# A change to a kernel

A Trainium2 kernel in raw Bass for eight cores. Each change is traced through the code before it is run; then its result is given, and at the end why.

## The inputs

From the reference program:

~~~python
kernel_name = 'mk_seq_postln_d1_jaxref_1024_2b0b7f'
~~~

The reference program's inputs, by name, type and shape, before any split over the cores:

~~~text
L0_attn_x: float32 [4, 4096, 1024]
L0_attn_W_in: float32 [1024, 3072]
L0_attn_b_in: float32 [3072]
L0_attn_k0: float32 [1, 1024, 128]
L0_attn_k1: float32 [1, 1024, 128]
L0_attn_gamma: float32 [1024]
L0_attn_beta: float32 [1024]
L0_attn_W_out: float32 [1024, 1024]
L0_attn_b_out: float32 [1024]
L0_ffn_norm1_w: float32 [1024]
L0_ffn_w1: float32 [4096, 1024]
L0_ffn_act_scale: float32 [1]
L0_ffn_act_bias: float32 [1]
L0_ffn_norm2_w: float32 [4096]
L0_ffn_w2: float32 [1024, 4096]
~~~

## The kernel

This version passes the check below. Parts that the changes do not touch are left out, as marked.

~~~python
import numpy as np
import ml_dtypes
import concourse.bass as bass
import concourse.mybir as mybir
from concourse.bass_utils import run_bass_kernel_spmd
F32 = mybir.dt.float32
BF16 = mybir.dt.bfloat16
F16 = mybir.dt.float16
F8 = mybir.dt.float8e4
OP = mybir.AluOpType
ACT = mybir.ActivationFunctionType
AX = mybir.AxisListType.X
BFnp = ml_dtypes.bfloat16
D = 1024
# ... lines 15 to 18 left out
NHALO = 2
NT = 16
NALL = NHALO + NT
NWELEM = float(HID * D)
LEAD = 8
# ... lines 24 to 49 left out
def build_nc():
# ... lines 51 to 54 left out
    x_halo = din("x_halo", [NHALO * TILE, D])
    hm = din("hm", [128, NHALO])
# ... lines 57 to 59 left out
    gamma_t = din("gamma_t", [128, 8])
    beta_t = din("beta_t", [128, 8])
    W_out = din("W_out", [D, D])
    b_out = din("b_out", [1, D])
    nw1_r = din("nw1_r", [1, D])
    w1_t = din("w1_t", [D, HID])
    as_i = din("as_i", [1, 1])
    ab_i = din("ab_i", [1, 1])
    nw2_r = din("nw2_r", [1, HID])
    w2_t = din("w2_t", [HID, D])
    phase_d = din("c_phase", [128, 896], BF16)
    out_d = nc.dram_tensor("out", [NT * TILE, D], F32, kind="ExternalOutput").ap()
    sc_w2 = nc.dram_tensor("sc_w2", [128, 16 * D], F8, kind="Internal").ap()
    sc_nw2 = nc.dram_tensor("sc_nw2", [1, HID], BF16, kind="Internal").ap()
    sc_xp = nc.dram_tensor("sc_xp", [NT * TILE, D], BF16, kind="Internal").ap()
    ar = Arena(nc)
# ... lines 76 to 82 stand in the diff
    beta_s = A("beta_s", [128, 8], F32)
    cc = A("cc", [128, 4], F32)
    asab = A("asab", [128, 2], F32)
    wsum = [A(f"wsum{i}", [128, 32], F32) for i in range(2)]
    wq = [A(f"wq{i}", [128, 4], F32) for i in range(2)]
    ln = {p: A("ln" + p, [128, 5 * NALL], F32) for p in "12"}
    stat = A("stat", [128, 8 * NT], F32)
    ch = A("ch", [128, 8 * 2 * NT], F32)
    mv3 = A("mv3", [128, 8 * NT], F32)
    bnst = A("bnst", [128, 24], F32)
# ... lines 93 to 98 left out
    Wg = [A(f"Wg{g}", [128, 8 * D], BF16) for g in range(3)]
# ... lines 100 to 102 left out
    Ktab = [[A(f"K{k}{n}", [128, D], BF16) for n in "CI"] for k in range(2)]
# ... lines 104 to 117 left out
    Pb = [A(f"Pb{i}", [128, D], BF16) for i in range(4)]
    y2 = A("y2", [128, D], BF16)
    y2T = A("y2T", [128, D], BF16)
    xpo = A("xpo", [128, D], BF16)
    lnj = A("lnj", [128, D], F8)
    kept_w = [A(f"kept{i}", [128, D], F8) for i in range(2)]
    o_stg = ar.cur
    stg = [A(f"stg{i}", [128, 1024], F32) for i in range(5)]
    ar.cur = o_wq1
    xr_head = [A(f"xrh{i}", [128, D], F32) for i in range(3)]
    v_head = [A(f"vh{i}", [128, D], BF16) for i in range(5)]
    xnT_head = [A(f"xnTh{i}", [128, D], BF16) for i in range(5)]
# ... lines 130 to 135 stand in the diff
    orow_in = A("orow_in", [1, D], BF16)
    ar.cur = o_wg
    wq2a = A("wq2a", [128, 16 * D], F8)
    wq2b = A("wq2b", [128, 16 * D], F8)
    t2f = [A(f"t2f{i}", [128, D], F32) for i in range(4)]
    ar.cur = o_kt
    r1s = [A(f"r1s{i}", [128, D], F32) for i in range(2)]
    ar.cur = o_rows
    nw1r = A("nw1r", [128, D], BF16)
    xpsq = A("xpsq", [128, D], BF16)
# ... lines 146 to 148 left out
    t1 = A("t1", [128, D], F32)
# ... lines 150 to 164 left out
    def xnT_b(j):
        return xnT_head[j] if j < 5 else xnT_own[(j - 5) % 4]
    from contextlib import ExitStack
    ctx = ExitStack()
    ps = [ctx.enter_context(nc.psum_tensor(f"ps{i}", [128, 1024], F32)) for i in range(4)]
    psT = [p.bitcast(BF16) for p in ps]
    def sem(name):
        return ctx.enter_context(nc.semaphore(name))
    def sems(name, n):
        return [sem(f"{name}{i}") for i in range(n)]
    from concourse.hw_specs import get_activation_tables
    sin_set = exp_set = None
    for _i, _funcs in enumerate(get_activation_tables(nc.m.arch).values()):
        fs = set(_funcs)
        if sin_set is None and ACT.Sin in fs:
            sin_set = _i
        if exp_set is None and {ACT.Identity, ACT.Square, ACT.Relu, ACT.Abs, ACT.Sign,
                                ACT.Ln, ACT.Exp}.issubset(fs):
            exp_set = _i
# ... lines 184 to 195 stand in the diff
    wq2b_in = sem("wq2b_in")
    ident_in, xpo_out = sem("ident_in"), sem("xpo_out")
    nw1_in, nw2_in, nw2_kept = sem("nw1_in"), sem("nw2_in"), sem("nw2_kept")
    xp_in = sems("xp_in", 3)
    out_done = sems("out_done", 2)
    row_mm, filt_mm, v_mm, x1_mm, x2_mm = (sem(n) for n in (
        "row_mm", "filt_mm", "v_mm", "x1_mm", "x2_mm"))
    f1_mm, i1_mm, f2_mm, i2_mm, o_mm, mean_mm, up_mm, down_mm = (sem(n) for n in (
        "f1_mm", "i1_mm", "f2_mm", "i2_mm", "o_mm", "mean_mm", "up_mm", "down_mm"))
    xn_turn, y2_turn, xq1_turn, xq2_turn = (sem(n) for n in (
# ... lines 206 to 211 stand in the diff
    t1_set, am1_set, m1_set, q1_set, xq1_set = (sem(n) for n in (
        "t1_set", "am1_set", "m1_set", "q1_set", "xq1_set"))
    t2_set, am2_set, acc_set, m2_set, q2_set, xq2_set = (sem(n) for n in (
        "t2_set", "am2_set", "acc_set", "m2_set", "q2_set", "xq2_set"))
    add_set, bn_set, mv_set = (sem(n) for n in ("add_set", "bn_set", "mv_set"))
    xnh_set, xnTh_set = sem("xnh_set"), sem("xnTh_set")
    sin_done, st1_set, st2_set, job_done, w2a_done = (sem(n) for n in (
        "sin_done", "st1_set", "st2_set", "job_done", "w2a_done"))
    sq1_set, rs1_set, relu_set, relu2_set, sq2_set, rs2_set = (sem(n) for n in (
        "sq1_set", "rs1_set", "relu_set", "relu2_set", "sq2_set", "rs2_set"))
    xnT_set, y2T_set, xq1T_set, xq2T_set = (sem(n) for n in (
        "xnT_set", "y2T_set", "xq1T_set", "xq2T_set"))
    st3_set, on_set = sem("st3_set"), sem("on_set")
    ones_set, xn_set, xg_set, xadd_set, xpo_set, h_set = (sem(n) for n in (
        "ones_set", "xn_set", "xg_set", "xadd_set", "xpo_set", "h_set"))
    rounded, w2_rounded = (sem(n) for n in ("rounded", "w2_rounded"))
# ... lines 228 to 233 left out
    def kept(k):
        return kept_out[k % 2], 16 * ((k - 96) // 2 + 1)
    mean_step = {8: 0, 13: 1}
    def w_piece(w, n):
        if w == 0:
            c, dc = divmod(n, 8)
            return (w1_t[dc * 128:(dc + 1) * 128, c * 1024:(c + 1) * 1024],
                    wq1[:, dc * HID + c * 1024:dc * HID + (c + 1) * 1024])
        return (w2_t[n * 128:(n + 1) * 128, :],
                (wq2a, wq2b)[n // 16][:, (n % 16) * D:(n % 16 + 1) * D])
# ... lines 244 to 254 stand in the diff
        ring += [("f2re", i - 1), ("f2im", i - 1)] if i >= 3 else []
        ring += [("o", i - 2)] if i >= 4 else []
        ring += [("x2", i - 1)] if i >= 3 else []
        ring += [("mean", mean_step[i])] if i in mean_step else []
        ring += [("t1", i + 2)] if LEAD <= i + 2 < NALL else []
        ring += [("i2", i - 1)] if i >= 3 else []
    ring += [("f2re", 17), ("f2im", 17), ("t3", 0), ("x2", 17), ("t2", 16), ("up", 0), ("i2", 17),
# ... lines 262 to 273 stand in the diff
        }[kind]
    def up_slot(t, c):
        return slot["up", c] if t == 0 else c % 2
    def down_slot(t):
        return 2 if t < NT - 1 else 0
    turns = []
    for _t in range(1, NT):
        turns += [(_t - 1, 0), (_t - 1, 1), (_t - 1, 2), (_t - 1, 3)]
        turns += [(_t + 1, None)] if _t + 1 < NT else []
    turns += [(NT - 1, c) for c in range(4)]
    def turn_half(t, c):
        return psT[3][:, D * (turns.index((t, c)) % 2):D * (turns.index((t, c)) % 2) + D]
    def xn_ready(j):
        return (xnh_set, j + 1) if j < LEAD else (xn_set, j - LEAD + 1)
    def xnT_ready(j):
        return (xnTh_set, j + 1) if j < LEAD else (xnT_set, j - LEAD + 1)
# ... lines 290 to 293 left out
    def lncol(pre, j, k):
        return ln[pre][:, 5 * j + k:5 * j + k + 1]
    def col(buf, n, t, i):
        return buf[:, n * t + i:n * t + i + 1]
    def xsrc(j):
        return x_halo[j * TILE:(j + 1) * TILE, :] if j < NHALO else \
            x_own[(j - NHALO) * TILE:(j - NHALO + 1) * TILE, :]
    def tensor_program(e):
        def pair(kind, j):
            n = ring.index((kind, j))
# ... lines 304 to 318 stand in the diff
            e.wait_ge(sin_done, 1)
            for n in range(2):
                i = pair("filt", 2 * k + n)
                for h in range(2):
                    mm = e.matmul(half(i, h), sine[:, n * 128:(n + 1) * 128],
                                  kT[k][:, h * 512:(h + 1) * 512], start=True, stop=True)
                mm.then_inc(filt_mm, 1)
        def project(kind, j, g, done):
            i = pair(kind, j)
            for h in range(2):
                for c in range(8):
                    mm = e.matmul(half(i, h), xnT_b(j)[:, c * 128:(c + 1) * 128],
                                  Wg[g][:, c * D + h * 512:c * D + (h + 1) * 512],
                                  start=(c == 0), stop=(c == 7))
            mm.then_inc(done, 1)
        def turn(half_ps, src, done):
            for c in range(8):
                mm = e.transpose(half_ps[:, c * 128:(c + 1) * 128],
                                 src[:, c * 128:(c + 1) * 128], ident[:])
            mm.then_inc(done, 1)
        def turn_xn(j):
            i = pair("t1", j)
# ... lines 341 to 343 left out
            turn(psT[i][:, 0:D], xn[j % 2], xn_turn)
        def turn_y2(j):
            i = pair("t2", j)
            e.wait_ge(y2_set, j - 1)
            turn(psT[i][:, 0:D], y2, y2_turn)
# ... lines 349 to 355 left out
        def turn_xq1(t):
            if t < 2:
                half_ps = psT[pair("t3", t)][:, 0:D]
            else:
                half_ps = turn_half(t, None)
                turn_free(t, None)
            e.wait_ge(xq1_set, t + 1)
            turn(half_ps, xq1, xq1_turn)
        def turn_xq2(t, c):
            turn_free(t, c)
            e.wait_ge(xq2_set, 4 * t + c + 1)
# ... lines 367 to 382 stand in the diff
                i = pair(kind, j)
                for h in range(2):
                    s = slice(h * 512, (h + 1) * 512)
                    e.matmul(half(i, h), wf[a], prev[:, s], start=True, stop=False)
                    mm = e.matmul(half(i, h), wf[b], cur[:, s], start=False, stop=True)
# ... lines 388 to 394 stand in the diff
            transform("f1re", "f1im", j, v_b(j - 1), v_b(j), f1_mm)
        def forward2(j):
            e.wait_ge(y1_set, j)
# ... lines 398 to 409 stand in the diff
            if j == NHALO:
                e.wait_ge(wo_in, 128)
            e.wait_ge(y2T_set, j - 1)
            for h in range(2):
                for c in range(8):
                    mm = e.matmul(half(i, h), y2T[:, c * 128:(c + 1) * 128],
                                  Wo[:, c * D + h * 512:c * D + (h + 1) * 512],
                                  start=(c == 0), stop=(c == 7))
            mm.then_inc(o_mm, 1)
        def mean(w):
            i = pair("mean", w)
            e.wait_ge(tot_set, w + 1)
            e.matmul(ps[i][:, 0:1], ones_sq[:], wq[w][:, 0:1], start=True,
                     stop=True).then_inc(mean_mm, 1)
        def up(t, c):
            u = 4 * t + c
            if t == 0:
                i = pair("up", c)
# ... lines 428 to 434 left out
            for h in range(2):
                for dc in range(8):
                    o = dc * HID + c * 1024 + h * 512
                    mm = e.matmul(half(i, h), xq1T[t % 2][:, dc * 128:(dc + 1) * 128],
                                  wq1[:, o:o + 512], start=(dc == 0), stop=(dc == 7))
            mm.then_inc(up_mm, 1)
        def down(t, c):
            i = down_slot(t)
            if c == 0:
                if t == 0:
                    e.wait_ge(*read_out(*ring_tail[2]))
                elif t < NT - 1:
# ... lines 447 to 451 left out
            elif t == 0 and c == 2:
                e.wait_ge(wq2b_in, 32)
            e.wait_ge(xq2T_set, 4 * t + c + 1)
            for h in range(2):
                for q in range(8):
                    n = c * 8 + q
                    o = (n % 16) * D + h * 512
                    mm = e.matmul(half(i, h), xq2T[c][:, q * 128:(q + 1) * 128],
                                  (wq2a, wq2b)[n // 16][:, o:o + 512],
                                  start=(c == 0 and q == 0), stop=(c == 3 and q == 7),
                                  skip_group_check=True)
            mm.then_inc(down_mm, 1)
        filters(0)
# ... lines 465 to 496 stand in the diff
                project_out(i - 2)
            if i >= 3:
                proj_x2(i - 1)
            if i in mean_step:
                mean(mean_step[i])
# ... lines 502 to 514 stand in the diff
        up(0, 2)
        turn_xq1(1)
        up(0, 3)
        project_out(17)
        for t in range(1, NT):
            up(t, 0)
            up(t, 1)
            turn_xq2(t - 1, 0)
            turn_xq2(t - 1, 1)
# ... lines 524 to 538 left out
        down(NT - 1, 0)
        turn_xq2(NT - 1, 2)
        down(NT - 1, 1)
        turn_xq2(NT - 1, 3)
        down(NT - 1, 2)
        down(NT - 1, 3)
    def vector_program(e):
        for i, val in enumerate((1e-5, 1e-8, -MAGIC)):
            e.memset(cc[:, i:i + 1], val).then_inc(cc_set, 1)
# ... lines 548 to 560 stand in the diff
                e.tensor_scalar(Ktab[k][n][:], ps[slot["filt", 2 * k + n]][:], 1.0, None,
                                OP.mult)._wait_ge(filt_mm, 2 * k + n + 1).then_inc(k_set, 1)
        def normalise(j):
            if j >= 2:
                e.wait_ge(xn_turn, j - 1)
# ... lines 566 to 582 stand in the diff
                e.tensor_scalar(v_b(j)[:], v_b(j)[:], hm_s[:, j:j + 1], None, OP.mult)._wait_ge(
                    v_raw, j + 1).then_inc(v_set, 1)
        def eval_x1(j):
# ... lines 586 to 597 stand in the diff
            if j > NHALO:
                e.wait_ge(o_mm, j - 2)
            e.tensor_scalar(y2T[:], psT[slot["t2", j]][:, 0:D], 1.0, None, OP.mult)._wait_ge(
# ... lines 601 to 610 stand in the diff
            elif j < 4:
                e.wait_ge(i1_mm, j - 1)
            else:
                e.wait_ge(i2_mm, j - 3)
            products(0, j)
        def products2(j):
            if j < 17:
                e.wait_ge(i1_mm, j + 1)
            else:
                e.wait_ge(i2_mm, 15)
            products(1, j)
        def gate1(j):
            if j >= 4:
                e.wait_ge(f2_mm, 2 * (j - 3))
            e.wait_ge(x1_set, j)
            e.tensor_tensor(y1[j % 3][:], ps[slot["i1", j]][:], x1_b[:], OP.mult)._wait_ge(
                i1_mm, j).then_inc(y1_set, 1)
        def gate2(j):
            if j > NHALO:
                e.wait_ge(y2_turn, j - 2)
            e.wait_ge(x2_set, j - 1)
            e.tensor_tensor(y2[:], ps[slot["i2", j]][:], x2_b[:], OP.mult)._wait_ge(
                i2_mm, j - 1).then_inc(y2_set, 1)
        def residual(j):
            b = xr_b(j)
            e.wait_ge(xadd_set, j - 1)
            e.scalar_tensor_tensor(b[:], b[:], 2.0, ps[slot["o", j]][:], OP.mult,
                                   OP.add)._wait_ge(o_mm, j - 1).then_inc(r_set, 1)
# ... lines 639 to 641 left out
        def mean_b(w):
            i = slot["mean", w]
            e.tensor_scalar(wq[w][:, 2:3], ps[i][:, 0:1], 1.0 / NWELEM, 1e-5, OP.mult,
# ... lines 645 to 647 left out
            e.tensor_scalar(wq[w][:, 3:4], wq[w][:, 2:3], -1.0, None,
                            OP.mult).then_inc(scale_set, 1)
        n16 = [0]
        chain_n = [0]
        def round_to(dst, src, m_col, ready, k, qs, ds):
            q = q16[n16[0] % 2]
            n16[0] += 1
            e.tensor_scalar(q[:], src, m_col, 1536.0, OP.mult, OP.add)._wait_ge(
                ready, k).then_inc(qs[0], 1)
            e.tensor_scalar(dst[:], q[:], -1536.0, None, OP.add)._wait_ge(*qs).then_inc(ds, 1)
        def scale_chain(t, pre, amax, w, rs_set, m_set):
# ... lines 659 to 661 left out
            e.tensor_scalar(c, amax, rs, 1e-5, OP.mult, OP.max)._wait_ge(
                rs_set, 2 * t + 2).then_inc(chain_set, 1)
            e.reciprocal(ic, c)._wait_ge(chain_set, n + 1).then_inc(chain_set, 1)
            e.tensor_scalar(m, ic, rs, 127.0, OP.mult, OP.mult)._wait_ge(
                chain_set, n + 2).then_inc(chain_set, 1)
            e.tensor_scalar(kk, c, wq[w][:, 2:3], 1.0 / 127.0, OP.mult, OP.mult).then_inc(m_set, 1)
        def quant1(t):
# ... lines 669 to 672 left out
            e.tensor_tensor(t1[:], xp_t[t % 3][:], nw1r[:], OP.mult)._wait_ge(
                *xp_landed(t)).then_inc(t1_set, 1)
            e.reduce_max(am, t1[:], axis=AX, apply_absolute_value=True)._wait_ge(
# ... lines 676 to 680 left out
            round_to(xq1, t1[:], col(ch, 8, 2 * t, 4), chain_set, chain_n[0],
                     (q1_set, t + 1), xq1_set)
        def eval_up(t, c):
# ... lines 684 to 686 left out
            e.tensor_tensor(t2f[c][:], t2f[c][:], nw2r[:, c * 1024:(c + 1) * 1024],
                            OP.mult)._wait_ge(sq2_set, u + 1).then_inc(t2_set, 1)
# ... lines 689 to 707 left out
        def add_stats(t):
# ... lines 709 to 714 left out
            e.scalar_tensor_tensor(o[:], ps[i][:], col(ch, 8, 2 * t + 1, 5), xp_t[t % 3][:],
                                   OP.mult, OP.add)._wait_ge(down_mm, 4 * t + 4).then_inc(
                add_set, 1)
            bs = bnst[:, 12 * (t % 2):12 * (t % 2) + 12]
            e.wait_ge(add_set, t + 1)
            for h in range(2):
                e.bn_stats(bs[:, h * 6:(h + 1) * 6],
                           o[:, h * 512:(h + 1) * 512]).then_inc(bn_set, 1)
            e.bn_aggr(mv3[:, 8 * t:8 * t + 2], bs)._wait_ge(bn_set, 2 * t + 2).then_inc(mv_set, 1)
            e.tensor_scalar(col(mv3, 8, t, 2), col(mv3, 8, t, 0), -1.0, None, OP.mult)._wait_ge(
                mv_set, 2 * t + 1).then_inc(mv_set, 1)
        normalise(0)
# ... lines 727 to 762 stand in the diff
                eval_v(i + 1)
            gate1(i)
            if i >= 3:
                products2(i - 1)
            if i == 17:
                quant1(0)
            if i >= 4:
                residual(i - 2)
            if i in mean_step:
# ... lines 772 to 808 left out
    def scalar_program(e):
# ... lines 810 to 812 left out
        def ln_stats(pre, j, n, src, done):
            nmu, sq, lnv, rs, nmr = (lncol(pre, j, k) for k in range(5))
            e.activation(lnj[:], src[:], ACT.Identity, scale=-1.0 / D, accum_out=nmu,
                         saturate=False).then_inc(done, 1)
            e.activation(lnj[:], src[:], ACT.Square, bias=nmu, accum_out=sq,
                         saturate=False)._wait_ge(done, 5 * n + 1).then_inc(done, 1)
            e.activation(lnv, sq, ACT.Ln, scale=1.0 / D, bias=eps5)._wait_ge(
                done, 5 * n + 2).then_inc(done, 1)
            e.activation(rs, lnv, ACT.Exp, scale=-0.5)._wait_ge(done, 5 * n + 3).then_inc(done, 1)
            e.activation(nmr, nmu, ACT.Identity, scale=rs)._wait_ge(
                done, 5 * n + 4).then_inc(done, 1)
        def ln1(j):
            e.wait_ge(*xr_landed(j))
            ln_stats("1", j, j, xr_b(j), st1_set)
        def ln2(j):
            e.wait_ge(r_set, j - 1)
            ln_stats("2", j, j - 2, xr_b(j), st2_set)
        def take_xnT(j):
            if j >= 9:
# ... lines 832 to 837 stand in the diff
            if t >= 2:
                e.wait_ge(up_mm, 4 * (t - 1))
            src = psT[slot["t3", t]][:, 0:D] if t < 2 else turn_half(t, None)
            e.activation(xq1T[t % 2][:], src, ACT.Identity)._wait_ge(
                xq1_turn, t + 1).then_inc(xq1T_set, 1)
        def take_xq2T(t, c):
            if t >= 1:
                e.wait_ge(down_mm, 4 * (t - 1) + c + 1)
            e.activation(xq2T[c][:], turn_half(t, c), ACT.Identity)._wait_ge(
                xq2_turn, 4 * t + c + 1).then_inc(xq2T_set, 1)
        def work(first, end):
            for k in range(first, end):
                kind, w, n = job(k)
                b = stg[k % 5]
                if kind == "sum":
                    e.activation(b[:], b[:], ACT.Abs, accum_out=wsum[w][:, n:n + 1])._wait_ge(
                        stg_in[k % 5], 16 * (k // 5 + 1)).then_inc(job_done, 1)
                else:
                    if kind == "round" and n == 0:
                        e.wait_ge(x2_mm, 4)
                        e.wait_ge(xpo_set, 1)
                    if k >= 98:
                        e.wait_ge(*kept(k - 2))
                    dst = w_piece(w, n)[1] if kind == "round" else kept_w[k % 2][:]
                    e.activation(dst, b[:], ACT.Sign, bias=nmagic,
                                 saturate=False)._wait_ge(rounded, k - 63).then_inc(job_done, 1)
        def w2_sign(n):
            if n == 0:
                e.wait_ge(v_mm, NALL)
            e.activation(w_piece(1, n)[1], stg[(NJ + n) % 5][:], ACT.Sign, bias=nmagic,
                         saturate=False)._wait_ge(w2_rounded, n + 1).then_inc(w2a_done, 1)
        def quant1(t):
# ... lines 870 to 876 left out
            e.activation(lnv, col(stat, 8, t, 0), ACT.Ln, scale=1.0 / D, bias=eps8)._wait_ge(
                sq1_set, t + 1).then_inc(rs1_set, 1)
            e.activation(rs, lnv, ACT.Exp, scale=-0.5)._wait_ge(
                rs1_set, 2 * t + 1).then_inc(rs1_set, 1)
        def relu(t, c):
# ... lines 882 to 884 left out
            if u == 0:
                e.wait_ge(P1_set, 68)
            if u == 1:
                e.wait_ge(P2_set, 64)
            if u >= 2:
                e.wait_ge(h_set, u - 1)
            e.activation(r1s[c % 2][:], ps[up_slot(t, c)][:], ACT.Relu,
                         scale=col(ch, 8, 2 * t, 5))._wait_ge(up_mm, u + 1).then_inc(relu_set, 1)
# ... lines 893 to 896 left out
        def power(t, c):
            u = 4 * t + c
            e.wait_ge(*((sq2_set, u) if u else (f1_mm, 34)))
            e.activation(sqj[:], t2f[c][:], ACT.Square, accum_out=col(ss2, 4, t, c))._wait_ge(
                h_set, u + 1).then_inc(sq2_set, 1)
        def quant2(t):
            lnv, rs = (col(ch, 8, 2 * t + 1, i) for i in (0, 1))
            e.activation(lnv, col(stat, 8, t, 2), ACT.Ln, scale=1.0 / HID, bias=eps8)._wait_ge(
                acc_set, 2 * t + 1).then_inc(rs2_set, 1)
            e.activation(rs, lnv, ACT.Exp, scale=-0.5)._wait_ge(
                rs2_set, 2 * t + 1).then_inc(rs2_set, 1)
        def norm(t):
            var, nmu, lnv, rs, nmr = (col(mv3, 8, t, i) for i in range(1, 6))
            o = out_t[t % 2]
            e.activation(lnv, var, ACT.Ln, bias=eps5)._wait_ge(mv_set, 2 * t + 1).then_inc(
                st3_set, 1)
            e.activation(rs, lnv, ACT.Exp, scale=-0.5)._wait_ge(st3_set, 3 * t + 1).then_inc(
                st3_set, 1)
            e.wait_ge(mv_set, 2 * t + 2)
            e.activation(nmr, nmu, ACT.Identity, scale=rs)._wait_ge(st3_set, 3 * t + 2).then_inc(
                st3_set, 1)
# ... lines 918 to 925 stand in the diff
        table(sin_set)
        e.activation(sine[:], phase[:], ACT.Sin, scale=float(np.float32(2.0 * np.pi / 256.0)))._wait_ge(
            phase_in, 16).then_inc(sin_done, 1)
        table(exp_set)
# ... lines 930 to 950 stand in the diff
            w2_sign(n)
        ln2(16)
        quant1(1)
        w2_sign(6)
        w2_sign(7)
        relu(0, 0)
        square(0, 0)
        w2_sign(8)
        power(0, 0)
# ... lines 960 to 1001 left out
        quant2(NT - 1)
        take_xq2T(NT - 1, 0)
        take_xq2T(NT - 1, 1)
        norm(NT - 2)
        take_xq2T(NT - 1, 2)
        take_xq2T(NT - 1, 3)
        norm(NT - 1)
    def gpsimd_program(e):
        for g in range(3):
# ... lines 1011 to 1020 stand in the diff
            e.wait_ge(xn_turn, j - 1)
            e.tensor_scalar(xn[j % 2][:], xr_b(j)[:], lncol("1", j, 3), lncol("1", j, 4), OP.mult,
                            OP.add)._wait_ge(st1_set, 5 * (j + 1)).then_inc(xn_set, 1)
        def normalise2(j):
            if j > NHALO:
# ... lines 1026 to 1046 stand in the diff
            for k in range(first, end):
                kind, w, n = job(k)
                b = stg[k % 5]
                if kind != "sum":
                    if n in (0, 16):
                        e.wait_ge(scale_set, 3 * w + 3)
                    e.tensor_scalar(b[:], b[:], wq[w][:, 1:2], MAGIC, OP.mult, OP.add)._wait_ge(
                        stg_in[k % 5], 16 * (k // 5 + 1)).then_inc(rounded, 1)
        def affine(t, c):
            u = 4 * t + c
            if t >= 1:
                e.wait_ge(q2_set, u - 3)
            else:
                e.wait_ge(x2_mm, 16)
            e.tensor_scalar(t2f[c][:], r1s[c % 2][:], asab[:, 0:1], asab[:, 1:2], OP.mult,
                            OP.add)._wait_ge(relu2_set, u + 1).then_inc(h_set, 1)
        def w2_round(n):
            k = NJ + n
            b = stg[k % 5]
            if n == 0:
                e.wait_ge(scale_set, 6)
            e.wait_ge(stg_in[k % 5], 16 * (k // 5 + 1))
# ... lines 1069 to 1082 stand in the diff
            if i == 17:
                e.wait_ge(v_raw, NALL)
                e.dma_start(out=nw1r[:], in_=nw1_r[0, :].partition_broadcast(128)).then_inc(nw1_in, 16)
# ... lines 1086 to 1101 stand in the diff
        w2_round(7)
        normalise2(16)
        w2_round(8)
        affine(0, 0)
        w2_round(9)
        w2_round(10)
        affine(0, 1)
        w2_round(11)
        w2_round(12)
        affine(0, 2)
# ... lines 1112 to 1119 left out
    def sync_program(e):
# ... lines 1121 to 1124 left out
        def xp_store(j):
            e.wait_ge(xpo_set, j - 1)
            e.dma_start(out=sc_xp[(j - NHALO) * TILE:(j - NHALO + 1) * TILE, :],
# ... lines 1128 to 1130 left out
        def xp_load(t):
            if t == 0:
                e.wait_ge(xpo_set, 12)
            elif t < 3:
# ... lines 1135 to 1140 left out
        def load(k):
            w, n = job(k)[1:] if k < NJ else (1, k - NJ)
            e.dma_start(out=stg[k % 5][:], in_=w_piece(w, n)[0]).then_inc(stg_in[k % 5], 16)
        def work(first, end):
            for k in range(first, end):
                e.wait_ge(job_done, k + 1)
                if k >= 96:
                    e.dma_start(out=sc_w2[:, (k - 96) * D:(k - 95) * D],
                                in_=kept_w[k % 2][:]).then_inc(kept_out[k % 2], 16)
                load(k + 5)
        def wq2b_load(h):
            if h == 0:
                e.wait_ge(x1_mm, NALL - 1)
# ... lines 1154 to 1157 left out
        def w2_next(first, end):
            for n in range(first, end):
                e.wait_ge(w2a_done, n + 1)
                load(NJ + n + 5)
        def store(t):
            e.wait_ge(on_set, t + 1)
            e.dma_start(out=out_d[t * TILE:(t + 1) * TILE, :], in_=out_t[t % 2][:]).then_inc(
                out_done[t % 2], 16)
        e.dma_start(out=phase[:], in_=phase_d[:, 0:768]).then_inc(phase_in, 16)
        xload(0)
        kT_load(0)
# ... lines 1169 to 1180 stand in the diff
            mid = (first + end) // 2
            work(first, mid)
            if 9 <= i + 3 < NALL:
                xload(i + 3)
            if i >= 5:
                xp_store(i - 3)
            if i == 16:
                xp_load(0)
            work(mid, end)
        e.wait_ge(f1_mm, 34)
# ... lines 1191 to 1229 left out
def kernel(L0_attn_x, L0_attn_W_in, L0_attn_b_in, L0_attn_k0, L0_attn_k1,
# ... lines 1231 to 1237 left out
    shared = {
# ... lines 1239 to 1242 left out
        "gamma_t": np.ascontiguousarray(
            np.asarray(L0_attn_gamma, np.float32).reshape(8, 128).T),
        "beta_t": np.ascontiguousarray(
            np.asarray(L0_attn_beta, np.float32).reshape(8, 128).T),
        "W_out": np.ascontiguousarray(np.asarray(L0_attn_W_out, np.float32)),
        "b_out": np.ascontiguousarray(np.asarray(L0_attn_b_out, np.float32)).reshape(1, D),
# ... lines 1249 to 1256 left out
    zeros_halo = np.zeros((NHALO * TILE, D), np.float32)
    hm0 = np.zeros((128, NHALO), np.float32)
    hm1 = np.ones((128, NHALO), np.float32)
    in_maps = []
    for core in range(8):
# ... lines 1262 to 1268 left out
        else:
            m["x_halo"] = np.ascontiguousarray(x[b, s - NHALO * TILE:s])
# ... lines 1271 to 1274 left out
    for core in range(8):
# ... lines 1276 to 1279 left out
~~~

## The check

Each version is built for the chip and then run in the instruction-level simulator with its race detector on. The run must end, and the outputs must be finite and agree with the reference within bounds. A version can fail by a data race, a semaphore race, a deadlock, NaN or inf, wrong values, a read of memory that it has not written, or a refusal by the build. The simulator fills memory that was never written with NaN and refuses most reads of bytes that still belong to an earlier tile. The race detector takes semaphore waits and drains, with what follows from them, as order. Queue order serves between TensorE's matmuls and transposes, except in the row-tile case below; on another engine it does not order a compute instruction's write after an earlier compute instruction's read, whatever the distance. It also counts as data races, when nothing orders them, two engines on one PSUM bank and 32-partition quadrant, reads included; two matmuls from different row tiles of one tiling mode into one bank and quadrant; and two Pool instructions in which different Q7 cores both read or both write the same 16 partitions, the cores being counted from each operand's start partition. A wait on an engine's compute instruction covers its earlier compute instructions. Most reads of SBUF or PSUM bytes last written under another tensor's name are refused, padding included.

## Change 1, to the kernel above

~~~diff
--- before.py
+++ after.py
@@ -76,7 +76,7 @@
     A = ar.alloc
     ones_sq = A("ones_sq", [128, 128], F32)
     ones_row = A("ones_row", [1, 128], BF16)
-    trig = A("trig", [128, 7 * 128], BF16)
+    trig = A("trig", [128, 6 * 128], BF16)
     ident = A("ident", [128, 128], BF16)
     hm_s = A("hm_s", [128, NHALO], F32)
     gamma_s = A("gamma_s", [128, 8], F32)
@@ -130,6 +130,7 @@
     ar.cur = o_wo
     phase = A("phase", [128, 768], BF16)
     sine = A("sine", [128, 768], F32)
+    beta_b = y2T
     ar.cur = o_stg
     kT = [A(f"kT{i}", [128, D], F32) for i in range(2)]
     row_in = A("row_in", [1, OPROJ], BF16)
@@ -184,12 +185,14 @@
     MAGIC = 12582912.0
     eps5, eps8, nmagic = (cc[:, i:i + 1] for i in range(3))
     wf = {n: trig[:, i * 128:(i + 1) * 128]
-          for i, n in enumerate(("f1a", "f2a", "f1b", "f2b", "i1", "i2", "ni1"))}
+          for i, n in enumerate(("f1a", "f2a", "f1b", "f2b", "i1", "i2"))}
     def half(i, h):
         return ps[i][:, h * 512:(h + 1) * 512]
     xr_in = sems("xr_in", 9)
     phase_in, row_ld, small_in, kT_in = sem("phase_in"), sem("row_ld"), sem("small_in"), sems("kT_in", 2)
-    win_in = sems("win_in", 3)
+    wv_in, win_in = sems("wv_in", 8), sems("win_in", 3)
+    gb_in, orow_ld = sem("gb_in"), sem("orow_ld")
+    beta_set, beta_mm, wg_set = sem("beta_set"), sem("beta_mm"), sems("wg_set", 3)
     wo_in = sem("wo_in")
     stg_in = sems("stg_in", 5)
     kept_out = sems("kept_out", 2)
@@ -206,6 +209,8 @@
         "xn_turn", "y2_turn", "xq1_turn", "xq2_turn"))
     cc_set, row_set, trig_set, k_set, v_raw, v_set = (sem(n) for n in (
         "cc_set", "row_set", "trig_set", "k_set", "v_raw", "v_set"))
+    G1_set, G2_set = sem("G1_set"), sem("G2_set")
+    re1_set, re2_set = sem("re1_set"), sem("re2_set")
     x1_set, x2_set, P1_set, P2_set, y1_set, y2_set, r_set = (sem(n) for n in (
         "x1_set", "x2_set", "P1_set", "P2_set", "y1_set", "y2_set", "r_set"))
     tot_set, scale_set, chain_set = (sem(n) for n in ("tot_set", "scale_set", "chain_set"))
@@ -244,11 +249,11 @@
     def has_v(i):
         return LEAD - 1 <= i and i + 1 < NALL
     ring = [("filt", 0), ("filt", 1), ("t1", 0), ("filt", 2), ("filt", 3), ("t1", 1), ("row", 0),
-            ("v", 0), ("t1", 2), ("v", 1), ("row", 1), ("t1", 3), ("v", 2), ("row", 2), ("t1", 4),
-            ("v", 3), ("row", 3), ("t1", 5), ("v", 4), ("t1", 6), ("v", 5), ("t1", 7), ("v", 6),
-            ("v", 7)]
+            ("v", 0), ("t1", 2), ("v", 1), ("t1", 3), ("row", 3), ("v", 2), ("t1", 4), ("v", 3),
+            ("t1", 5), ("v", 4), ("t1", 6), ("v", 5), ("t1", 7), ("v", 6), ("row", 1), ("v", 7)]
     for i in range(1, NALL):
         ring += [("f1re", i), ("f1im", i), ("x1", i)]
+        ring += [("row", 2)] if i == 2 else []
         ring += [("t2", i - 2)] if i >= 4 else []
         ring += [("v", i + 1)] if has_v(i) else []
         ring += [("i1", i)]
@@ -262,12 +267,13 @@
              ("o", 16), ("up", 1), ("t2", 17), ("up", 2), ("t3", 1), ("up", 3), ("o", 17)]
     slot = {use: n % 4 for n, use in enumerate(ring)}
     ring_tail = {slot[use]: use for use in ring[-4:]}
+    row_nth = {0: 1, 3: 2, 1: 3, 2: 4}
     def read_out(kind, j):
         return {
-            "row": (row_set, j + 1), "filt": (k_set, j + 1), "v": (v_raw, j + 1),
+            "row": (row_set, row_nth.get(j, 0)), "filt": (k_set, j + 1), "v": (v_raw, j + 1),
             "x1": (x1_set, j), "x2": (x2_set, j - 1),
-            "f1re": (P1_set, 4 * j - 2), "f1im": (P1_set, 4 * j),
-            "f2re": (P2_set, 4 * j - 6), "f2im": (P2_set, 4 * j - 4),
+            "f1re": (re1_set, j), "f1im": (P1_set, 4 * j),
+            "f2re": (re2_set, j - 1), "f2im": (P2_set, 4 * j - 4),
             "i1": (y1_set, j), "i2": (y2_set, j - 1), "o": (r_set, j - 1),
             "mean": (scale_set, 3 * j + 1), "up": (relu_set, j + 1),
             "t1": xnT_ready(j), "t2": (y2T_set, j - 1), "t3": (xq1T_set, j + 1),
@@ -304,15 +310,33 @@
             if n >= 4:
                 e.wait_ge(*read_out(*ring[n - 4]))
             return slot[kind, j]
-        def row(g):
+        def row_beta(g):
             i = pair("row", g)
             if g == 0:
+                e.wait_ge(beta_set, 1)
+            else:
+                e.wait_ge(win_in[g], 128)
+            for c in range(8):
+                if g == 0:
+                    e.wait_ge(wv_in[c], 16)
+                for h in range(2):
+                    mm = e.matmul(half(i, h), beta_b[:, c * 128:(c + 1) * 128],
+                                  Wg[g][:, c * D + h * 512:c * D + (h + 1) * 512],
+                                  start=(c == 0), stop=False)
+                mm.then_inc(beta_mm, 1)
+        def row_bias(g):
+            if g == 3:
+                i = pair("row", g)
+                e.wait_ge(orow_ld, 16)
+            else:
+                i = slot["row", g]
+            if g == 0:
                 e.wait_ge(ones_set, 2)
-                e.wait_ge(row_ld, 32)
+                e.wait_ge(row_ld, 16)
             for h in range(2):
                 src = row_in[:, g * D + h * 512:g * D + (h + 1) * 512] if g < 3 else \
                     orow_in[:, h * 512:(h + 1) * 512]
-                mm = e.matmul(half(i, h), ones_row[:], src, start=True, stop=True)
+                mm = e.matmul(half(i, h), ones_row[:], src, start=(g == 3), stop=True)
             mm.then_inc(row_mm, 1)
         def filters(k):
             e.wait_ge(kT_in[k], 16)
@@ -367,16 +391,16 @@
             turn(turn_half(t, c), xq2o[c], xq2_turn)
         def proj_v(j):
             if j == 0:
-                e.wait_ge(win_in[0], 128)
-            e.wait_ge(xg_set, j + 1)
+                e.wait_ge(wg_set[0], 8)
+            e.wait_ge(*xnT_ready(j))
             project("v", j, 0, v_mm)
         def proj_x1(j):
             if j == 1:
-                e.wait_ge(win_in[1], 128)
+                e.wait_ge(wg_set[1], 8)
             project("x1", j, 1, x1_mm)
         def proj_x2(j):
             if j == NHALO:
-                e.wait_ge(win_in[2], 128)
+                e.wait_ge(wg_set[2], 8)
             project("x2", j, 2, x2_mm)
         def transform(re, im, j, prev, cur, done):
             for kind, a, b in ((re, "f1a", "f1b"), (im, "f2a", "f2b")):
@@ -388,7 +412,7 @@
                 mm.then_inc(done, 1)
         def forward1(j):
             if j == 1:
-                e.wait_ge(trig_set, 3)
+                e.wait_ge(trig_set, 2)
                 e.wait_ge(v_set, 2)
             else:
                 e.wait_ge(v_raw, j + 1)
@@ -398,12 +422,12 @@
             transform("f2re", "f2im", j, y1[(j - 1) % 3], y1[j % 3], f2_mm)
         def inverse(kind, j, ready, n, done):
             i = pair(kind, j)
-            for k, w in enumerate(("i1", "i2", "ni1", "i2")):
+            for k, w in enumerate(("i1", "i2")):
                 e.wait_ge(ready, n + k + 1)
                 for h in range(2):
                     s = slice(h * 512, (h + 1) * 512)
                     mm = e.matmul(half(i, h), wf[w], Pb[k][:, s], start=(k == 0),
-                                  stop=(k == 3), skip_group_check=True)
+                                  stop=(k == 1), skip_group_check=True)
             mm.then_inc(done, 1)
         def project_out(j):
             i = pair("o", j)
@@ -465,32 +489,36 @@
         turn_xn(0)
         filters(1)
         turn_xn(1)
-        row(0)
+        row_beta(0)
         proj_v(0)
         turn_xn(2)
+        row_bias(0)
         proj_v(1)
-        row(1)
         turn_xn(3)
+        row_bias(3)
         proj_v(2)
-        row(2)
         turn_xn(4)
         proj_v(3)
-        row(3)
         turn_xn(5)
         proj_v(4)
         turn_xn(6)
         proj_v(5)
         turn_xn(7)
         proj_v(6)
+        row_beta(1)
+        row_bias(1)
         proj_v(7)
         for i in range(1, NALL):
             forward1(i)
             proj_x1(i)
+            if i == 2:
+                row_beta(2)
+                row_bias(2)
             if i >= 4:
                 turn_y2(i - 2)
             if has_v(i):
                 proj_v(i + 1)
-            inverse("i1", i, P1_set, 4 * (i - 1), i1_mm)
+            inverse("i1", i, G1_set, 2 * (i - 1), i1_mm)
             if i >= 3:
                 forward2(i - 1)
             if i >= 4:
@@ -502,13 +530,13 @@
             if LEAD <= i + 2 < NALL:
                 turn_xn(i + 2)
             if i >= 3:
-                inverse("i2", i - 1, P2_set, 4 * (i - 3), i2_mm)
+                inverse("i2", i - 1, G2_set, 2 * (i - 3), i2_mm)
         forward2(17)
         turn_xq1(0)
         proj_x2(17)
         turn_y2(16)
         up(0, 0)
-        inverse("i2", 17, P2_set, 60, i2_mm)
+        inverse("i2", 17, G2_set, 30, i2_mm)
         project_out(16)
         up(0, 1)
         turn_y2(17)
@@ -548,13 +576,20 @@
         def row(g):
             dst, scale = (brow[g], 1.0) if g < 3 else (bo, 0.5)
             e.tensor_scalar(dst[:], ps[slot["row", g]][:], scale, None, OP.mult)._wait_ge(
-                row_mm, g + 1).then_inc(row_set, 1)
+                row_mm, row_nth[g]).then_inc(row_set, 1)
+        def beta_cols():
+            e.tensor_scalar(beta_b[:].rearrange("p (c r) -> p c r", c=8),
+                            beta_s[:].unsqueeze(2).to_broadcast([128, 8, 128]), 1.0, None,
+                            OP.mult)._wait_ge(gb_in, 32).then_inc(beta_set, 1)
+        def scale_wv():
+            for c in range(8):
+                w = Wg[0][:, c * D:(c + 1) * D]
+                e.tensor_scalar(w, w, gamma_s[:, c:c + 1], None, OP.mult)._wait_ge(
+                    beta_mm, c + 1).then_inc(wg_set[0], 1)
         def tables():
             e.tensor_scalar(trig[:, 0:512], sine[:, 0:512], 1.0, None, OP.mult)._wait_ge(
                 sin_done, 1).then_inc(trig_set, 1)
             e.tensor_scalar(trig[:, 512:768], sine[:, 512:768], 1.0 / 128.0, None,
-                            OP.mult).then_inc(trig_set, 1)
-            e.tensor_scalar(trig[:, 768:896], sine[:, 512:640], -1.0 / 128.0, None,
                             OP.mult).then_inc(trig_set, 1)
         def filters(k):
             for n in range(2):
@@ -566,17 +601,14 @@
             e.tensor_scalar(xn[j % 2][:], xr_b(j)[:], lncol("1", j, 3), lncol("1", j, 4), OP.mult,
                             OP.add)._wait_ge(st1_set, 5 * (j + 1)).then_inc(xnh_set, 1)
         def take_xnT(j):
-            if j == 0:
-                e.wait_ge(small_in, 80)
-            e.tensor_tensor(xnT_b(j)[:].rearrange("p (c r) -> p c r", c=8),
-                            psT[slot["t1", j]][:, 0:D].rearrange("p (c r) -> p c r", c=8),
-                            gamma_s[:].unsqueeze(2).to_broadcast([128, 8, 128]),
-                            OP.mult)._wait_ge(xn_turn, j + 1).then_inc(xnTh_set, 1)
+            e.tensor_scalar(xnT_b(j)[:], psT[slot["t1", j]][:, 0:D], 1.0, None, OP.mult)._wait_ge(
+                xn_turn, j + 1).then_inc(xnTh_set, 1)
         def eval_v(j):
             if j >= LEAD:
                 e.wait_ge(f1_mm, 2 * (j - 2))
             if j == 0:
                 e.wait_ge(row_set, 1)
+                e.wait_ge(small_in, 48)
             e.tensor_tensor(v_b(j)[:], ps[slot["v", j]][:], brow[0][:], OP.add)._wait_ge(
                 v_mm, j + 1).then_inc(v_raw, 1)
             if j < NHALO:
@@ -586,12 +618,14 @@
             if j >= 2:
                 e.wait_ge(y1_set, j - 1)
             if j == 1:
-                e.wait_ge(row_set, 4)
+                e.wait_ge(row_set, 3)
             e.tensor_tensor(x1_b[:], ps[slot["x1", j]][:], brow[1][:], OP.add)._wait_ge(
                 x1_mm, j).then_inc(x1_set, 1)
         def eval_x2(j):
             if j >= 3:
                 e.wait_ge(y2_set, j - 2)
+            else:
+                e.wait_ge(row_set, 4)
             e.tensor_tensor(x2_b[:], ps[slot["x2", j]][:], brow[2][:], OP.add)._wait_ge(
                 x2_mm, j - 1).then_inc(x2_set, 1)
         def take_y2T(j):
@@ -601,10 +635,17 @@
                 y2_turn, j - 1).then_inc(y2T_set, 1)
         def products(k, j):
             n, mm, done = ((j, f1_mm, P1_set), (j - 1, f2_mm, P2_set))[k]
-            for m, (part, tab) in enumerate(((0, 0), (0, 1), (1, 1), (1, 0))):
-                i = slot["f%d%s" % (k + 1, ("re", "im")[part]), j]
-                e.tensor_tensor(Pb[m][:], ps[i][:], Ktab[k][tab][:], OP.mult)._wait_ge(
-                    mm, 2 * n - 1 + part).then_inc(done, 1)
+            copied, summed = ((re1_set, G1_set), (re2_set, G2_set))[k]
+            C, I = Ktab[k]
+            im = ps[slot["f%dim" % (k + 1), j]]
+            e.tensor_tensor(Pb[2][:], im[:], I[:], OP.mult)._wait_ge(mm, 2 * n).then_inc(done, 1)
+            e.tensor_tensor(Pb[1][:], Pb[0][:], I[:], OP.mult)._wait_ge(copied, n).then_inc(done, 1)
+            e.tensor_tensor(Pb[0][:], Pb[0][:], C[:], OP.mult).then_inc(done, 1)
+            e.tensor_tensor(Pb[3][:], im[:], C[:], OP.mult).then_inc(done, 1)
+            e.tensor_tensor(Pb[0][:], Pb[0][:], Pb[2][:], OP.subtract)._wait_ge(
+                done, 4 * n - 1).then_inc(summed, 1)
+            e.tensor_tensor(Pb[1][:], Pb[1][:], Pb[3][:], OP.add)._wait_ge(
+                done, 4 * n).then_inc(summed, 1)
         def products1(j):
             if j == 1:
                 e.wait_ge(k_set, 4)
@@ -727,36 +768,39 @@
         filters(0)
         take_xnT(0)
         normalise(1)
+        beta_cols()
         filters(1)
         take_xnT(1)
         normalise(2)
-        tables()
+        scale_wv()
+        take_xnT(2)
+        normalise(3)
         row(0)
         eval_v(0)
-        take_xnT(2)
-        normalise(3)
+        tables()
+        take_xnT(3)
+        row(3)
         eval_v(1)
+        normalise(4)
+        take_xnT(4)
+        eval_v(2)
+        normalise(5)
+        take_xnT(5)
+        eval_v(3)
+        normalise(6)
+        take_xnT(6)
+        eval_v(4)
+        normalise(7)
+        take_xnT(7)
+        eval_v(5)
+        eval_v(6)
         row(1)
-        take_xnT(3)
-        normalise(4)
-        eval_v(2)
-        row(2)
-        take_xnT(4)
-        normalise(5)
-        eval_v(3)
-        row(3)
-        take_xnT(5)
-        normalise(6)
-        eval_v(4)
-        take_xnT(6)
-        normalise(7)
-        eval_v(5)
-        take_xnT(7)
-        eval_v(6)
         eval_v(7)
         for i in range(1, NALL):
             products1(i)
             eval_x1(i)
+            if i == 2:
+                row(2)
             if i >= 4:
                 take_y2T(i - 2)
             if has_v(i):
@@ -832,6 +876,25 @@
                 e.wait_ge(x2_mm, j - 5)
             e.activation(xnT_b(j)[:], psT[slot["t1", j]][:, 0:D], ACT.Identity)._wait_ge(
                 xn_turn, j + 1).then_inc(xnT_set, 1)
+        def scale_w(g):
+            for c in range(8):
+                w = Wg[g][:, c * D:(c + 1) * D]
+                e.activation(w, w, ACT.Identity, scale=gamma_s[:, c:c + 1])._wait_ge(
+                    beta_mm, 8 * g + c + 1).then_inc(wg_set[g], 1)
+        def copy_re1(j):
+            if 2 <= j < 4:
+                e.wait_ge(i1_mm, j - 1)
+            elif j >= 4:
+                e.wait_ge(i2_mm, j - 3)
+            e.activation(Pb[0][:], ps[slot["f1re", j]][:], ACT.Identity)._wait_ge(
+                f1_mm, 2 * j - 1).then_inc(re1_set, 1)
+        def copy_re2(j):
+            if j < 17:
+                e.wait_ge(i1_mm, j + 1)
+            else:
+                e.wait_ge(i2_mm, 15)
+            e.activation(Pb[0][:], ps[slot["f2re", j]][:], ACT.Identity)._wait_ge(
+                f2_mm, 2 * j - 3).then_inc(re2_set, 1)
         def take_xq1T(t):
             if t == 0:
                 e.wait_ge(xpo_set, 13)
@@ -918,8 +981,8 @@
             e.activation(o[:], o[:], ACT.Identity, bias=nmr, scale=rs)._wait_ge(
                 st3_set, 3 * t + 3).then_inc(on_set, 1)
         e.dma_start(out=ident[:], in_=phase_d[:, 768:896]).then_inc(ident_in, 16)
-        e.dma_start(out=gamma_s[:], in_=gamma_t).then_inc(small_in, 16)
-        e.dma_start(out=beta_s[:], in_=beta_t).then_inc(small_in, 16)
+        e.dma_start(out=gamma_s[:], in_=gamma_t).then_inc(gb_in, 16)
+        e.dma_start(out=beta_s[:], in_=beta_t).then_inc(gb_in, 16)
         e.dma_start(out=hm_s[:], in_=hm).then_inc(small_in, 16)
         e.dma_start(out=asab[:, 0:1], in_=as_i[0, :].partition_broadcast(128)).then_inc(small_in, 16)
         e.dma_start(out=asab[:, 1:2], in_=ab_i[0, :].partition_broadcast(128)).then_inc(small_in, 16)
@@ -930,21 +993,29 @@
         e.wait_ge(cc_set, 3)
         for j in range(LEAD):
             ln1(j)
+        scale_w(1)
+        copy_re1(1)
+        copy_re1(2)
+        scale_w(2)
         for i in range(3, NALL):
             first, end = jobs_of(i)
+            copy_re1(i)
             if i >= 5:
                 ln2(i - 3)
             if i == 17:
                 quant1(0)
+            mid = (first + end) // 2
+            work(first, mid)
+            copy_re2(i - 1)
+            if i == 17:
                 for n in range(3):
                     w2_sign(n)
-            mid = (first + end) // 2
-            work(first, mid)
             if LEAD <= i + 2 < NALL:
                 ln1(i + 2)
             work(mid, end)
             if LEAD <= i + 2 < NALL:
                 take_xnT(i + 2)
+        copy_re2(17)
         take_xq1T(0)
         ln2(15)
         for n in range(3, 6):
@@ -1011,10 +1082,10 @@
             for c in range(8):
                 e.dma_start(out=Wg[g][:, c * D:(c + 1) * D],
                             in_=W_in[c * 128:(c + 1) * 128, g * D:(g + 1) * D]).then_inc(
-                    win_in[g], 16)
+                    wv_in[c] if g == 0 else win_in[g], 16)
             if g == 0:
                 e.dma_start(out=row_in[:], in_=b_in).then_inc(row_ld, 16)
-                e.dma_start(out=orow_in[:], in_=b_out).then_inc(row_ld, 16)
+                e.dma_start(out=orow_in[:], in_=b_out).then_inc(orow_ld, 16)
                 e.memset(ones_row[:], 1.0).then_inc(ones_set, 1)
                 e.memset(ones_sq[:], 1.0).then_inc(ones_set, 1)
         def normalise1(j):
@@ -1026,21 +1097,9 @@
                 e.wait_ge(xpo_out, 16 * (j - 2))
             e.tensor_scalar(xpo[:], xr_b(j)[:], lncol("2", j, 3), lncol("2", j, 4), OP.mult,
                             OP.add)._wait_ge(st2_set, 5 * (j - 1)).then_inc(xpo_set, 1)
-        def beta_head(j):
-            if j == 0:
-                e.wait_ge(small_in, 80)
-            s = xnT_b(j)[:].rearrange("p (c r) -> p c r", c=8)
-            e.tensor_tensor(s, s, beta_s[:].unsqueeze(2).to_broadcast([128, 8, 128]),
-                            OP.add)._wait_ge(*xnT_ready(j)).then_inc(xg_set, 1)
-        def gamma_beta(j):
-            e.wait_ge(*xnT_ready(j))
-            for c in range(8):
-                s = xnT_b(j)[:, c * 128:(c + 1) * 128]
-                op = e.tensor_scalar(s, s, gamma_s[:, c:c + 1], beta_s[:, c:c + 1], OP.mult, OP.add)
-            op.then_inc(xg_set, 1)
         def xadd(j):
             if j == NHALO:
-                e.wait_ge(row_set, 4)
+                e.wait_ge(row_set, 2)
             b = xr_b(j)
             e.tensor_tensor(b[:], b[:], bo[:], OP.add)._wait_ge(*xn_ready(j)).then_inc(xadd_set, 1)
         def work(first, end):
@@ -1069,14 +1128,12 @@
             e.tensor_scalar(b[:], b[:], wq[1][:, 1:2], MAGIC, OP.mult, OP.add).then_inc(
                 w2_rounded, 1)
         e.dma_start(out=sc_nw2, in_=nw2_r).then_inc(nw2_kept, 16)
-        for j in range(LEAD):
-            beta_head(j)
         e.wait_ge(filt_mm, 4)
+        e.wait_ge(trig_set, 2)
         for c in range(8):
             e.dma_start(out=Wo[:, c * D:(c + 1) * D],
                         in_=W_out[c * 128:(c + 1) * 128, :]).then_inc(wo_in, 16)
-        for j in range(NHALO, 6):
-            xadd(j)
+        xadd(NHALO)
         for i in range(3, NALL):
             first, end = jobs_of(i)
             mid = (first + end) // 2
@@ -1086,16 +1143,12 @@
                 for n in range(5):
                     w2_round(n)
             work(first, mid)
-            if LEAD <= i + 1 < NALL:
-                gamma_beta(i + 1)
             if i >= 5:
                 normalise2(i - 3)
             work(mid, end)
-            if i + 3 >= 6 and i + 3 <= LEAD - 1:
-                xadd(i + 3)
+            xadd(i)
             if LEAD <= i + 2 < NALL:
                 normalise1(i + 2)
-                xadd(i + 2)
         w2_round(5)
         normalise2(15)
         w2_round(6)
@@ -1169,12 +1222,15 @@
         kT_load(1)
         xload(1)
         xload(2)
-        e.wait_ge(win_in[0], 128)
+        for c in range(8):
+            e.wait_ge(wv_in[c], 16)
         for j in range(3, 9):
             xload(j)
+        e.wait_ge(filt_mm, 4)
+        load(0)
+        load(1)
         e.wait_ge(row_mm, 4)
-        e.wait_ge(filt_mm, 4)
-        for k in range(5):
+        for k in range(2, 5):
             load(k)
         for i in range(3, NALL):
             first, end = jobs_of(i)
~~~

### Trace

1. Hunks in order.
- `trig` shrinks to 6*128 columns and `wf` drops `ni1`.
- `beta_b = y2T` is a second use of that buffer.
- New semaphores: `wv_in`, `gb_in`, `orow_ld`, `beta_set`, `beta_mm`, `wg_set`, `G1_set`, `G2_set`, `re1_set`, `re2_set`.
- The ring is reordered for the rows, and `row_nth` and `read_out` are edited.
- `row` on the PE splits into `row_beta` and `row_bias`; the projections wait on `wg_set`.
- `inverse` uses two products, `Pb[0]` and `Pb[1]`.
- Vector: `beta_cols`, `scale_wv`, shorter `tables`, plain `take_xnT`, rewritten `products`, new head order.
- Scalar: `scale_w`, `copy_re1`, `copy_re2`, and DMA semaphores split.
- GpSimd: per-chunk `wv_in`, `beta_head` and `gamma_beta` removed, `xadd` moved, a wait on `trig_set`.
- Sync: waits on eight `wv_in`; `load(0)` and `load(1)` moved ahead of the `row_mm` wait.

2. `trig`: the six names reach column 768, and `tables` writes 0:512 and 512:768 with two increments. `e.wait_ge(trig_set, 2)` matches. Nothing printed reads column 768 or beyond.

3. Head ring by hand. Slots: t1,0 is 2; filt,3 is 0; t1,1 is 1; row,0 is n=6, slot 2; v,0 is slot 3; t1,2 slot 0; v,1 slot 1; t1,3 slot 2; row,3 is n=11, slot 3. Does `row_bias(0)` still own slot 2 when it issues after `turn_xn(2)`? The uses between are slots 3 and 0, and `turn_xn(3)` at n=10 waits `row_set` 1. So the group stays alone in its banks. `row_bias(3)` waits `v_raw` 1, then `turn_xn(5)` at n=15 waits `row_set` 2, which `row_nth[3]` gives. `row,1` is n=21, slot 1, after t1,6; `v,7` waits v,5.

4. Can the head hang? Vector reaches `scale_wv` after `normalise(2)`. It needs `beta_mm` 1 to 8, from `row_beta(0)`, which needs `beta_set` (earlier on Vector), `xnTh_set` 1 and the `wv_in` loads. `proj_v(0)` then needs `wg_set[0]` 8 and `k_set` 3. `row(0)` needs `row_mm` 1, from `row_bias(0)` after `turn_xn(2)`, whose slot needs `k_set` 4, already done. `row(3)` needs `row_mm` 2, behind v_raw 1, which `eval_v(0)` gives before it. `row(1)` follows `eval_v(6)`; PE issues row 1 after `proj_v(6)`. No cycle appears.

5. Math of the bias: each 128-column block of `beta_b` holds beta of chunk c repeated, so `beta_b.T @ Wg` is beta·W on every row. `row_bias` adds b_in with `start=False` into the same group. The scaling by `gamma_s[:, c:c + 1]` is per contraction row, after `beta_mm` for that chunk. Scalar's count `8 * g + c + 1` gives 9 to 16 for g=1 and 17 to 24 for g=2, in PE order.

6. Is `gamma_s` loaded before Scalar reads it? Its wait on `beta_mm` follows PE's wait on `beta_set`, which follows Vector's `gb_in` 32. Yes. `asab` lost the GpSimd wait `small_in`; `affine(0,0)` waits `x2_mm` 16, behind PE waits on `v_raw`, behind `eval_v(0)`'s `small_in` 48. Covered.

7. `y2T` is overwritten by `take_y2T(2)`. That waits `y2_turn` 1, which PE increments at i=4, after `row_beta(2)` at i=2. The PE reads are covered.

8. Staging overlay: `stg[0]` and `stg[1]` lie on `kT`, each 4096 bytes, and wait `filt_mm` 4. `row_in` and `orow_in` lie further on, under `load(2)` and `load(3)`, which wait `row_mm` 4. PE reaches that at i=2 without any job result. `Wo` over `sine` waits `filt_mm` 4 and `trig_set` 2.

9. Steady loop, PSUM release. `f1re` is freed at `re1_set` j, after the Scalar copy, its only reader; `f1im` at `P1_set` 4j, which follows both reads of `im`. Scalar's order `scale_w(1)`, `copy_re1(1)`, `copy_re1(2)`, `scale_w(2)` suits PE: `proj_x1(1)` needs `wg_set[1]`, and row 2 comes after `forward1(2)`. `copy_re1(2)` waits `i1_mm` 1, so `Pb[0]` has been read by PE. No hang here either.

10. Inside `products`, n=1, k=0. The instructions in order:
- a: writes `Pb[2]` from `im`, waits `f1_mm` 2.
- b: `e.tensor_tensor(Pb[1][:], Pb[0][:], I[:], OP.mult)._wait_ge(copied, n)` reads `Pb[0]`.
- c: `e.tensor_tensor(Pb[0][:], Pb[0][:], C[:], OP.mult).then_inc(done, 1)` writes `Pb[0]`.
- d: writes `Pb[3]`.
- s: `Pb[0] - Pb[2]`, waits `done` 3.
- t: `Pb[1] + Pb[3]`, waits `done` 4.

What orders c's write after b's read of the same 2048 bytes per partition? c carries no wait. b's wait is on Scalar's `re1_set` 1, met before b starts, so it says nothing of b's completion. The first wait that covers b is s's `done` 3, which stands after c. Only Vector queue order is left, and the check states that off TensorE queue order does not order a write after an earlier read. The Trainium skill's Vector page calls the DRAIN between Vector instructions a start-to-start gap, not a data-visibility fence.

11. Could the kernel rely on such order elsewhere? `eval_x1` waits on Vector's own `y1_set` j-1 before rewriting `x1_b`, which Vector's own `gate1` read; `eval_x2` does the same with `y2_set`. Those waits have no other purpose, so the pair in step 10 is exposed, on each trip: `products1(1)`, a middle trip, and `products2(17)` alike.

12. The rest of `products`: s rewrites `Pb[0]` after c with `done` 3, and t's `done` 4 covers b and d. Next-trip writes of `Pb[1]` to `Pb[3]` follow `i1_mm` or `i2_mm`, which follow `G1_set` or `G2_set`. Those close; only b against c stays open.

13. Remaining: `xadd(i)` in the GpSimd loop waits `xn_ready(i)`, and `residual(i - 2)` needs `xadd_set` i-3, behind it. `row_beta` alternates halves in two different banks; whether a group check minds is not shown, though each zero region, per the Trainium skill's PSUM page, is one 2 KiB bank and holds one group.

14. Weighing: no hang, unwritten read or wrong value was followed to an end. The unordered write of `Pb[0]` by c against b's read holds on every schedule and is met first in `products1(1)`. The expected report is a data race on `Pb0` between two Vector instructions.

Verdict before the run: it fails with a data race (chance of passing: 5 in 100).

### Result

The version passed the check. It also gave the right result on a Trainium2 chip.

## Why change 1 passed

A near version failed with a data race:

~~~text
RaceCondition: Single-core race (core 0)
WRITE(Wo_68) without proper synchronization with prior op READ(beta_b_127) which is PE instruction #26, but this WRITE is only synchronized with PE instructions through #16. The current op is SDMA packets on SWDGE queue 0 (qPoolDynamic) engines 0,1,2,3,4,5,6,7,8,9,10,11,12,13,14,15 (#29 on engine 0).
Prior Instruction I-634 :  PE Matmult out=[dt.float32@ps2_set+512:[[1024, 128], [1, 512]]] in=[dt.bfloat16@Wg0_65_set+512:[[8192, 128], [1, 512]], dt.bfloat16@beta_b_127_set:[[1024, 128], [1, 128]]] start_tensor_calc=True stop_tensor_calc=False tile_size=(128, 128) tile_position=(0, 0)  update:S[beta_mm]++1
[cut]
~~~

From that version to this one:

~~~diff
--- before.py
+++ after.py
@@ -131,5 +131,5 @@
     phase = A("phase", [128, 768], BF16)
     sine = A("sine", [128, 768], F32)
-    beta_b = A("beta_b", [128, D], BF16)
+    beta_b = y2T
     ar.cur = o_stg
     kT = [A(f"kT{i}", [128, D], F32) for i in range(2)]
@@ -1130,4 +1130,5 @@
         e.dma_start(out=sc_nw2, in_=nw2_r).then_inc(nw2_kept, 16)
         e.wait_ge(filt_mm, 4)
+        e.wait_ge(trig_set, 2)
         for c in range(8):
             e.dma_start(out=Wo[:, c * D:(c + 1) * D],
~~~

The near version's `beta_b` was its own allocation under `ar.cur = o_wo`, behind `sine`. GpSimd's `Wo` loads cover those bytes and waited only on `filt_mm` 4. Recounted on PE: `filters(0)` 4, `turn_xn(0)` 8 and `filters(1)` 4 make #16. `turn_xn(1)` adds 8, so #26 is `row_beta(0)`, c = 0, h = 1, as the message prints. The rule, from message and check: a DMA write needs a semaphore path from another engine's earlier read.

Here `beta_b = y2T` takes the tile out of that region. `take_y2T(2)`, its next writer, waits for `y2_turn` 1, which PE raises after `row_beta(2)`.

`e.wait_ge(trig_set, 2)` covers Vector's `sine` reads in `tables`, now behind `scale_wv`; `filt_mm` 4 does not reach them, and the removed `beta_head` waits on `xnTh_set`, which stood before the `Wo` loads on GpSimd, had covered them. That second race was not run alone.

In `products`, no printed wait separates the read of `Pb[0]` for `Pb[1]` from the in-place write to `Pb[0]`. The pass shows only that the detector accepted it. Likely the writer's own read of those bytes replaces the earlier reader in its record; not run. The right result on the chip does not settle the order either: the Vector page has the next op start once the pipe is empty, but adds that an op that is not held starts earlier, and by the page's model nothing printed holds this write, since its SBUF operands start in the same quadrant as those before it.

The trace in hindsight. Step 14 went wrong: it turned step 10's "Only Vector queue order is left", which is true of the printed code, into a race that "holds on every schedule". The code quoted is right, and the check's wording points that way, so wording and result disagree for this pair. Unchecked was that the writer is in place: it reads `Pb[0]` itself, on the same engine, directly after the other reader, unlike the write-only `eval_x1`.

Step 11's "Those waits have no other purpose" was an inference from an author's caution, not proof that the detector needs them. Step 10 also took the Vector page's DRAIN warning, which concerns read-after-write visibility, as support for a write-after-read hazard; the page does not settle that hazard either way.

Steps 7 and 8 closed the real places correctly, if briefly. The printed code alone does not show how the detector records an in-place reader. Step 14's first remark, no hang, unwritten read or wrong value, holds.

To carry over. When a change places a new tile over, or delays the readers of, bytes that a later DMA overwrites, recount the semaphore wait before that DMA against the last reader on each engine. Do not carry a read-after-write warning over to an in-place write behind a read on the same Vector queue.
